# A change to a kernel

A Trainium2 kernel in raw Bass for eight cores. Each change is traced through the code before it is run; then its result is given, and at the end why.

## The inputs

From the reference program:

~~~python
kernel_name = 'mk_adaln_d1_jaxref_r4_1b4b87'
~~~

The reference program's inputs, by name, type and shape, before any split over the cores:

~~~text
L0_attn_x: float32 [8, 512, 512]
L0_attn_Wk: float32 [512, 512]
L0_attn_Wv: float32 [512, 512]
L0_attn_Wr: float32 [512, 512]
L0_attn_Wo: float32 [512, 512]
L0_attn_time_decay: float32 [16, 32]
L0_attn_time_first: float32 [16, 32]
L0_ffn_w_gate_up: float32 [4096, 512]
L0_ffn_w_proj: float32 [512, 2048]
L0_c: float32 [8, 512]
L0_wmod: float32 [512, 3072]
~~~

## The kernel

This version passes the check below. Parts that the changes do not touch are left out, as marked.

~~~python
import math
from contextlib import ExitStack
import concourse.bass as bass
from concourse import mybir
F32 = mybir.dt.float32
F32R = mybir.dt.float32r
BF16 = mybir.dt.bfloat16
ALU = mybir.AluOpType
ACT = mybir.ActivationFunctionType
CORES = 8
P = 128
T = 512
D = 512
HID = 2048
KD = D // P
TT = T // P
HALF = T // 2
GROUP = 64
NJ = HID // P
BLOCK = 1024
PIECE = 512
N_MOD = 6 * KD
RING_MOD = 4
RING_RAW = 3
RING_MORE = 4
RING_PROJ = 4
RING_GU = 6
RING_Q = 8
RING_SCALE = 4
RING_HID = 3
RING_SQ = 3
LN_EPS = 1e-5
DEN_EPS = 1e-6
W_MIN, W_MAX = math.exp(-10.0), math.exp(10.0)
RMS_EPS = 2.0 ** -23
SCALE_MIN = 1.0011717677116394e-08
SA = tuple(2 * k for k in range(KD))
CA = tuple(2 * k + 1 for k in range(KD))
GA, SB, CB, GB = (tuple(range(2 * KD + n * KD, 3 * KD + n * KD)) for n in range(4))
BLOCKS = [("gu", 0), ("gu", 1)]
for i in range(NJ // 2 - 1):
    BLOCKS += [("gu", 2 * i + 2), ("proj", i), ("gu", 2 * i + 3)]
BLOCKS += [("proj", NJ // 2 - 1)]
POSITION = {blk: q for q, blk in enumerate(BLOCKS)}
N_BLOCKS = len(BLOCKS)
ATTN_BLOCKS = 5
MORE_FROM = ATTN_BLOCKS + RING_RAW
LAST_BY_DMA = NJ - 5
PLACED = (0, 1, N_BLOCKS - 1)
PIECES = 3
MORE = 2
SINGLE = 3
N_PAIRS = (N_BLOCKS - SINGLE - 1) // 2
LAST_UNIT = SINGLE + N_PAIRS
PARTS_UNTIL = (4, 7, 10, 12, 14, 16, 18, 20, 22, 25, 27, 29, 31)
PIECES_BEFORE = 2 * (ATTN_BLOCKS + 1)
STEPS_BEFORE = 2 * (ATTN_BLOCKS + 1) + 1
GB_BESIDE = {4: GB[:1], 5: GB[1:2], 6: GB[2:3], 7: GB[3:]}
GATE_BESIDE = 10
CLAMP_BETWEEN = SINGLE + 4
SPLIT_FIRST = NJ - 3
POOL_OUT = (0, 1)
VECTOR_OUT = (2, 3)
SUM_BESIDE = 3
KVR_PARTS = [(c, ws) for c in (0, 1) for ws in (slice(0, 1), slice(1, 3))] + [(c, slice(0, 3)) for c in range(2, KD)]
T1_BANKS = (0, 1, 2, 7)
KVR_BANKS = ((3, 4, 5), (0, 1, 2))
Y_BANKS = (4, 5, 3, 6)
BCAST_BANK = 6
MEAN_BANK = 7
T2_BANKS = ((0, 1), (2, 3))
UP_BANKS = (4, 5, 6)
HOLD_BANKS = (6, 2)
C_BANK = 6
WARM_UP, WARM_UP_AGAIN = 70, 12
def attn_ffn_block(nc, x, c_row, wmod_t, w_kvr, w_o, blocks, decay_in, first_in, out):
# ... lines 77 to 79 left out
    with ExitStack() as ctx:
        def sem(name):
            return ctx.enter_context(nc.semaphore(name))
        def keep(name, shape, dt, stack=ctx):
            return stack.enter_context(nc.sbuf_tensor(name, shape, dt))
        bank = [ctx.enter_context(nc.psum_tensor(f"bank{n}", [P, PIECE], F32)) for n in range(8)]
# ... lines 86 to 96 left out
        q_sign_first = keep("q_sign_first", [P, 4, BLOCK], BF16)
        with ExitStack() as early:
            wo_raw = keep("wo_raw", [P, KD, D], F32, early)
        q_sign_last = keep("q_sign_last", [P, 2, BLOCK], BF16)
        sg = keep("sg", [P, 2, T], F32)
        with ExitStack() as early:
            keep("h_first", [P, 2, KD, T], F32, early)
            xn1 = keep("xn1", [P, TT, D], F32, early)
        with ExitStack() as early:
# ... lines 106 to 114 left out
        xn2 = keep("xn2", [P, TT, D], F32)
        h2f = keep("h2f", [P, KD, HALF], F32)
        hid_s = keep("hid_s", [P, RING_HID, 2, T], F32R)
        hid = keep("hid", [P, 2, T], F32)
        hid_sq = keep("hid_sq", [P, RING_SQ, T], F32)
        ssq = keep("ssq", [P, T], F32)
        gb_rows = keep("gb_rows", [P, D], F32)
        wq_gu = keep("wq_gu", [P, RING_GU, KD, 2, P], F32R)
        wmod_sb = keep("wmod_sb", [P, RING_MOD, 2, D], F32)
        xs = keep("xs", [P, TT, D], F32)
# ... lines 125 to 127 left out
        raw = keep("raw", [P, RING_RAW, BLOCK], F32)
        q_abs = keep("q_abs", [P, RING_Q, BLOCK], BF16)
        q_sign = keep("q_sign", [P, 2, BLOCK], BF16)
        q_scale = keep("q_scale", [P, RING_SCALE, BLOCK], BF16)
        q_mask = keep("q_mask", [P, 2, BLOCK], BF16)
        c_silu = keep("c_silu", [P, D], F32)
        ga_rows = keep("ga_rows", [P, D], F32)
        ident = keep("ident", [P, P], F32)
        ones = keep("ones", [P, P], F32)
        diag = keep("diag", [P, KD, P], F32)
        group_mean = keep("group_mean", [P, P], BF16)
        mod = keep("mod", [P, N_MOD], F32)
# ... lines 140 to 150 left out
        inv = keep("inv", [P, TT], F32)
# ... lines 152 to 154 left out
        wmod_in = [sem(f"wmod_in{i}") for i in range(RING_MOD)]
        kvr_in = [sem(f"kvr_in{n}") for n in range(len(KVR_PARTS))]
        wo_in = sem("wo_in")
# ... lines 158 to 164 left out
        c_ready = sem("c_ready")
        decay1 = sem("decay1")
        decay_ready = sem("decay_ready")
        mod_done = sem("mod_done")
        gate_step = sem("gate_step")
        diag_ready = sem("diag_ready")
        bcast_filled = sem("bcast_filled")
        bcast_read = sem("bcast_read")
# ... lines 173 to 197 left out
        num_done = sem("num_done")
        prod_done = sem("prod_done")
        rec_done = sem("rec_done")
        rwf_ready = sem("rwf_ready")
        wo_scaled = sem("wo_scaled")
        y_filled = sem("y_filled")
        x2_ready = sem("x2_ready")
        abs_ready = sem("abs_ready")
# ... lines 206 to 229 left out
        out_scaled = sem("out_scaled")
        vector_out_ready = sem("vector_out_ready")
        pool_out_ready = sem("pool_out_ready")
        def gu_place(j):
            return (j + 2) % RING_GU
        def wait_wq(engine, q):
            if q in PLACED:
                engine.wait_ge(placed, PLACED.index(q) + 1)
            else:
                rounds = len([b for b in range(q % RING_Q, q + 1, RING_Q) if b not in PLACED])
                engine.wait_ge(wq_landed[q % RING_Q], rounds * 16)
        def quantized_place(engine, q):
            kind, n = BLOCKS[q]
            if kind == "gu":
                if n >= RING_GU:
                    engine.wait_ge(up_filled, 2 * (n - RING_GU) + 2)
                return wq_gu[:, gu_place(n)].rearrange("p k g n -> p (k g n)")
            engine.wait_ge(kvr_filled, 3 * KD)
            if n >= RING_PROJ:
                engine.wait_ge(down_done, 2 * (n - RING_PROJ) + 2)
            return wq_proj[:, n % RING_PROJ].rearrange("p a n -> p (a n)")
# ... lines 251 to 260 left out
        def beside(j, first, count):
            return range(min(first + PIECES * j, count), min(first + PIECES * (j + 1), count))
        def pieces_beside(j):
            more = range(min(max(j - 2, 0), MORE), min(max(j - 1, 0), MORE))
            all_before = PIECES_BEFORE
            return range(min(all_before + PIECES * max(j - 1, 0) + more.start, 2 * N_BLOCKS),
                         min(all_before + PIECES * j + more.stop, 2 * N_BLOCKS))
        def unit_of(q):
            return q if q < SINGLE else min(SINGLE + (q - SINGLE) // 2, LAST_UNIT)
        def abs_block(q):
            return q_abs[:, (q + 1) % RING_Q]
# ... lines 272 to 283 left out
        def abs_unit(n):
            lo, hi = unit_range(n, RING_Q)
            return q_abs[:, lo:hi].rearrange("p a n -> p (a n)")
# ... lines 287 to 300 left out
                return q_mask.rearrange("p a n -> p (a n)")
            return q_mask[:, n % 2]
        def parts_beside(j):
            return range(PARTS_UNTIL[j - 1] if j else 1, PARTS_UNTIL[j]) if j < len(PARTS_UNTIL) else range(0)
        def columns_2_bank(n, k):
            return bank[T2_BANKS[n][k // 2]][:, (k % 2) * HALF:(k % 2 + 1) * HALF]
        def sq_sum(j):
            return (ssq, wv)[j % 2][:]
        def half_of(rows, k, n):
            return rows[:, k, n * HALF:(n + 1) * HALF]
        block = ctx.enter_context(nc.Block())
        @block.sync
        def _(sp):
            def load_wmod(i):
                if i >= RING_MOD:
                    sp.wait_ge(mod_done, 2 * (i - RING_MOD) + 2)
                sp.dma_start(wmod_sb[:, i % RING_MOD], wmod_v[i]).then_inc(wmod_in[i % RING_MOD], 16)
            def load_kvr(n):
                c, ws = KVR_PARTS[n]
                sp.dma_start(kvr_raw[:, c, ws], w_kvr[c][:, ws]).then_inc(kvr_in[n], 16)
            def load_raw(q):
                if MORE_FROM <= q < MORE_FROM + RING_MORE:
                    sp.wait_ge(kvr_filled, 3 * KD)
                elif q >= RING_RAW:
                    before = q - RING_RAW if q < MORE_FROM else q - RING_RAW - RING_MORE
# ... lines 326 to 368 left out
        def _(pe):
            def mean_of_groups(q, piece):
                pe.wait_ge(abs_ready, q + 1)
                if 2 * q + piece > 0:
                    pe.wait_ge(mean_read, 2 * q + piece)
                if (q, piece) == divmod(pieces_beside(GATE_BESIDE).start, 2):
                    pe.wait_ge(bcast_read, 2)
                nc.tensor.matmul(bank[MEAN_BANK][:], group_mean[:], abs_block(q)[:, piece * PIECE:(piece + 1) * PIECE],
                                 start=True, stop=True).then_inc(mean_filled, 1)
# ... lines 378 to 421 left out
            def rows_2(n):
                for t in (0, 1):
                    pe.wait_ge(xn2_ready, 2 * n + t + 1)
                    for k in range(KD):
                        into = bank[T2_BANKS[n][k // 2]]
                        col = (k % 2) * HALF + t * P
                        mm = nc.tensor.transpose(into[:, col:col + P], xn2[:, 2 * n + t, k * P:(k + 1) * P], ident[:])
                        if t == 1:
                            mm.then_inc(t2_filled, 1)
# ... lines 431 to 484 left out
            for c in range(1, KD):
                for w in range(3):
# ... lines 487 to 490 left out
                        mean_of_groups(0, 0)
                    if (c, w) == (2, 0):
                        mean_of_groups(0, 1)
                        broadcast_gate(0, BCAST_BANK)
                    if c == 2 and w > 0:
                        mean_of_groups(1, w - 1)
            pe.wait_ge(exp_ready, KD - 1)
            pe.wait_ge(er_ready, KD - 1)
            pe.wait_ge(wv_ready, KD - 1)
            pe.wait_ge(bcast_read, 1)
            for c in range(KD):
                pe.wait_ge(wo_scaled, c + 1)
                pe.wait_ge(rwf_ready, c + 1)
                for t in range(TT):
                    project(t, c)
                if c == 1:
                    mean_of_groups(2, 0)
                if c == 2:
                    mean_of_groups(2, 1)
            mean_of_groups(3, 0)
            mean_of_groups(3, 1)
            rows_2(0)
            mean_of_groups(4, 0)
            pe.wait_ge(x2_ready, 2)
            first_tiles(0, 0)
            mean_of_groups(4, 1)
            first_tiles(0, 1)
            rows_2(1)
            mean_of_groups(5, 0)
            first_tiles(1, 0)
            first_tiles(1, 1)
            mean_of_groups(5, 1)
            for j in range(NJ):
                pieces = [divmod(p, 2) for p in pieces_beside(j)]
                sooner = 1 if j < 2 else 0
# ... lines 526 to 563 left out
        def _(act):
            def magnitude(q):
                act.wait_ge(raw_in[raw_place(q)], raw_round(q) * 16)
                if q >= RING_Q:
                    wait_wq(act, q - RING_Q)
                nc.scalar.activation(abs_block(q), raw_block(q), ACT.Abs).then_inc(abs_ready, 1)
            def sign_of(q):
                if q == 0:
                    act.wait_ge(kvr_filled, 3)
                    act.wait_ge(h_lo_ready, KD)
                if q == ATTN_BLOCKS:
                    act.wait_ge(y_filled, TT)
                nc.scalar.activation(sign_block(q), raw_block(q), ACT.Sign).then_inc(sign_ready, 1)
            def abs_and_sign(q):
                magnitude(q)
                sign_of(q)
            def take_mean(q, piece):
                act.wait_ge(mean_filled, 2 * q + piece + 1)
                if q >= RING_SCALE and piece == 0:
                    act.wait_ge(value_ready, unit_of(q - RING_SCALE) + 1)
                nc.scalar.activation(q_scale[:, (q + 1) % RING_SCALE, piece * PIECE:(piece + 1) * PIECE],
                                     bank[MEAN_BANK][:], ACT.Copy).then_inc(mean_read, 1)
            def split_hi(n):
                c, ws = KVR_PARTS[n]
                act.wait_ge(kvr_in[n], 16)
                nc.scalar.activation(kvr_hi[:, c, ws], kvr_raw[:, c, ws], ACT.Copy).then_inc(kvr_hi_ready, 1)
            def take_gate(n, rows, into):
                act.wait_ge(bcast_filled, n + 1)
                nc.scalar.activation(rows[:], bank[into][:], ACT.Copy).then_inc(bcast_read, 1)
            act.wait_ge(consts, 5)
            act.wait_ge(c_in, 16)
            nc.scalar.activation(c_one[:], c_one[:], ACT.Silu).then_inc(silu_c, 1)
            act.wait_ge(c_filled, 1)
            nc.scalar.activation(c_silu[:], bank[C_BANK][:], ACT.Copy).then_inc(c_ready, 1)
            nc.scalar.activation(silu_table[:], minus_half[:, 0:1], ACT.Exp)
            def columns(k):
# ... lines 600 to 619 left out
            def exp_k(c):
                act.wait_ge(kvr_filled, 3 * c + 1)
                if c >= 2:
                    act.wait_ge(wv_ready, c - 1)
                nc.scalar.activation(kw[:, c % 2, :], bank[KVR_BANKS[c % 2][0]][:], ACT.Exp).then_inc(exp_ready, 1)
            def exp_r(c):
                act.wait_ge(kvr_filled, 3 * c + 2)
                if c >= 2:
                    act.wait_ge(prod_done, c - 1)
                e = er[:, c % 2, :]
                nc.scalar.activation(e, bank[KVR_BANKS[c % 2][1]][:], ACT.Exp, scale=-1.0).then_inc(er_ready, 1)
                act.wait_ge(er_ready, c + 1)
                nc.scalar.activation(e, e, ACT.Copy, bias=1.0).then_inc(er1_ready, 1)
            def diagonals(n, cols):
                act.wait_ge(gate_step, 4 * n + 4)
                if n > 0:
                    act.wait_ge(bcast_filled, n)
                for k in range(KD):
                    nc.scalar.activation(diag[:, k, :], ident[:], ACT.Copy,
                                         scale=mod[:, cols[k]:cols[k] + 1]).then_inc(diag_ready, 1)
            exp_k(0)
            split_hi(2)
            split_hi(3)
            exp_r(0)
            split_hi(4)
            exp_k(1)
            exp_r(1)
            abs_and_sign(0)
            split_hi(5)
            take_mean(0, 0)
            diagonals(0, GA)
            exp_k(2)
            take_mean(0, 1)
            take_gate(0, ga_rows, BCAST_BANK)
            abs_and_sign(1)
            exp_r(2)
            take_mean(1, 0)
            take_mean(1, 1)
            abs_and_sign(2)
            exp_k(3)
            exp_r(3)
            abs_and_sign(3)
            abs_and_sign(4)
            magnitude(5)
            take_mean(2, 0)
            magnitude(6)
            take_mean(2, 1)
            nc.scalar.activation(silu_table[:], decay[:, 0:1], ACT.Silu)
            def columns_2(n, k, out, done):
                act.wait_ge(t2_filled, n * KD + 2 * (k // 2) + 2)
                act.wait_ge(mod_done, CB[k] + 1)
                nc.scalar.activation(out, columns_2_bank(n, k), ACT.Identity, scale=mod[:, CB[k]:CB[k] + 1],
                                     bias=mod[:, SB[k]:SB[k] + 1]).then_inc(done, 1)
            def normalize_half(n):
                act.wait_ge(shift_ready, n + 1)
                for t in (2 * n, 2 * n + 1):
                    nc.scalar.activation(xn2[:, t, :], xs[:, t], ACT.Identity, scale=rstd[:, TT + t:TT + t + 1],
                                         bias=shift[:, t:t + 1]).then_inc(xn2_ready, 1)
            take_mean(3, 0)
            take_mean(3, 1)
            for n in range(2):
                normalize_half(n)
                if n == 0:
                    take_mean(4, 0)
                else:
                    sign_of(5)
                for k in range(KD):
                    columns_2(n, k, half_of(h2[:, 0], k, n), h2_hi_ready)
                for k in range(KD):
                    if n > 0:
                        act.wait_ge(h2_lo_ready, k + 1)
                    columns_2(n, k, h2f[:, k, :], h2f_ready)
                if n == 0:
                    take_mean(4, 1)
            take_mean(5, 0)
            def split_hid(j):
                act.wait_ge(hid_ready, j + 1)
                if j >= RING_HID:
                    act.wait_ge(down_done, j - RING_HID + 1)
                nc.scalar.activation(hid_s[:, j % RING_HID, 0, :], hid[:, j % 2, :], ACT.Copy).then_inc(hi_ready, 1)
            def square(j):
                if j == 1:
                    act.wait_ge(num_done, KD)
                before = j - RING_SQ
                if 2 <= before <= LAST_BY_DMA:
# ... lines 705 to 709 left out
            def weight_step(u):
                (sign_of if u % 2 else magnitude)(u // 2)
            for j in range(NJ):
# ... lines 713 to 717 left out
                if j >= 2:
                    act.wait_ge(hid_ready, j - 1)
                nc.scalar.activation(sg[:, j % 2, :], bank[UP_BANKS[2 * j % 3]][:], ACT.Silu).then_inc(silu_ready, 1)
                if j == 0:
                    take_mean(ATTN_BLOCKS, 1)
                    take_mean(ATTN_BLOCKS + 1, 0)
                if j == GATE_BESIDE:
                    take_gate(1, gb_rows, MEAN_BANK)
                for q, piece in pieces[0:1] if j > 1 else ():
                    take_mean(q, piece)
                for u in steps[0:1]:
                    weight_step(u)
                if j == 0:
                    take_mean(ATTN_BLOCKS + 1, 1)
                for q, piece in pieces[1:2] if j != 1 else ():
                    take_mean(q, piece)
                if j == GATE_BESIDE - 1:
                    diagonals(1, GB)
# ... lines 736 to 750 left out
        def _(dve):
# ... lines 752 to 759 left out
            def variance(lo, hi):
                for s in range(lo, hi):
                    dve.wait_ge(ln_stats, s + 1)
                    nc.vector.bn_aggr(ln_mv[:, s, :], ln_st[:, s, :]).then_inc(ln_step, 1)
                dve.wait_ge(ln_step, hi)
                nc.vector.tensor_scalar(ln_ve[:, lo:hi], ln_mv[:, lo:hi, 1], LN_EPS, None, ALU.add).then_inc(ln_var, 1)
            def normalize(s, dst, rows):
                nc.vector.tensor_scalar(dst, rows, ln_mv[:, s, 0:1], rstd[:, s:s + 1],
                                        ALU.subtract, ALU.mult).then_inc(xn_ready, 1)
            def modulation(n, start=0.0):
                dve.wait_ge(wmod_in[n // 2 % RING_MOD], (n // 2 // RING_MOD + 1) * 16)
                w = wmod_sb[:, n // 2 % RING_MOD, n % 2, :]
                nc.vector.tensor_tensor_reduce(w, w, c_silu[:], 1.0, start, ALU.mult, ALU.add,
                                               mod[:, n:n + 1]).then_inc(mod_done, 1)
            def clamp(n, cols, step):
                gate, s = mod[:, cols[0]:cols[-1] + 1], sign[:, n, :]
                if step == 0:
                    dve.wait_ge(mod_done, cols[-1] + 1)
                    nc.vector.tensor_scalar(s, gate, 0.0, 2.0, ALU.is_ge, ALU.mult).then_inc(gate_step, 1)
                elif step == 1:
                    dve.wait_ge(gate_step, 4 * n + 1)
                    nc.vector.tensor_scalar(s, s, -1.0, None, ALU.add).then_inc(gate_step, 1)
                elif step == 2:
                    dve.wait_ge(gate_step, 4 * n + 2)
                    nc.vector.tensor_tensor(gate, gate, s, ALU.mult).then_inc(gate_step, 1)
                else:
                    dve.wait_ge(gate_step, 4 * n + 3)
                    nc.vector.scalar_tensor_tensor(out=gate, in0=gate, scalar=0.25, in1=s, op0=ALU.max,
                                                   op1=ALU.mult).then_inc(gate_step, 1)
            def last_block(n):
                return n if n < SINGLE else min(SINGLE + 2 * (n - SINGLE) + 1, N_BLOCKS - 1)
            def clamp_scale(n):
                dve.wait_ge(mean_read, 2 * last_block(n) + 2)
                nc.vector.tensor_scalar(scale_unit(n), scale_unit(n), SCALE_MIN, None, ALU.max).then_inc(scale_ready, 1)
            def rest(n):
                dve.wait_ge(scale_ready, n + 1)
                nc.vector.tensor_tensor(scale_unit(n), scale_unit(n), abs_unit(n), ALU.subtract).then_inc(rest_ready, 1)
            def edge(n):
                dve.wait_ge(rest_ready, n + 1)
                nc.vector.tensor_tensor(mask_unit(n), scale_unit(n), abs_unit(n), ALU.is_lt).then_inc(mask_ready, 1)
            def value(n):
                dve.wait_ge(rest_ready, n + 1)
                nc.vector.tensor_tensor(abs_unit(n), abs_unit(n), scale_unit(n), ALU.add).then_inc(value_ready, 1)
            def mask(n):
                dve.wait_ge(mask_ready, n + 1)
                dve.wait_ge(value_ready, n + 1)
                nc.vector.tensor_tensor(abs_unit(n), abs_unit(n), mask_unit(n), ALU.mult).then_inc(masked, 1)
            def signed(n):
                dve.wait_ge(masked, n + 1)
                dve.wait_ge(sign_ready, last_block(n) + 1)
                nc.vector.tensor_tensor(abs_unit(n), abs_unit(n), sign_unit(n), ALU.mult).then_inc(signed_ready, 1)
            def signed_in_place(n):
                dst = quantized_place(dve, last_block(n))
                dve.wait_ge(masked, n + 1)
                dve.wait_ge(sign_ready, last_block(n) + 1)
                nc.vector.tensor_tensor(dst, abs_unit(n), sign_unit(n), ALU.mult).then_inc(placed, 1)
            def quantize_part(u):
                pair, third = divmod(u, 3)
# ... lines 818 to 821 left out
                        clamp_scale(n)
                    signed(n - 1)
                elif third == 1:
                    if SINGLE < n < CLAMP_BETWEEN:
                        clamp_scale(n)
                    if n > SINGLE:
                        rest(n)
                else:
                    edge(n)
                    value(n)
# ... lines 832 to 854 left out
            def clip(c):
                k_w = kw[:, c % 2, :]
                dve.wait_ge(exp_ready, c + 1)
                nc.vector.tensor_scalar(k_w, k_w, W_MIN, W_MAX, ALU.max, ALU.min).then_inc(clip_done, 1)
            def first_weight(c):
                k_w = kw[:, c % 2, :]
                dve.wait_ge(clip_done, c + 1)
                nc.vector.tensor_tensor(k_w[:, 0:1], k_w[:, 0:1], first[:, c:c + 1], ALU.mult).then_inc(first_done, 1)
            def den_scan(c):
                dve.wait_ge(first_done, c + 1)
                if c >= 2:
                    dve.wait_ge(rwf_ready, c - 1)
                nc.vector.tensor_tensor_scan(den[:, c % 2, :], decay[:, c:c + 1].to_broadcast([P, T]), kw[:, c % 2, :], 0.0,
                                             ALU.mult, ALU.add).then_inc(den_done, 1)
            def weighted(c):
                dve.wait_ge(kvr_filled, 3 * c + 3)
                dve.wait_ge(first_done, c + 1)
                if c >= 1:
                    dve.wait_ge(num_done, c)
                nc.vector.tensor_tensor(wv[:], bank[KVR_BANKS[c % 2][2]][:], kw[:, c % 2, :], ALU.mult).then_inc(wv_ready, 1)
            def num_scan(c):
                dve.wait_ge(wv_ready, c + 1)
                nc.vector.tensor_tensor_scan(num[:, c % 2, :], decay[:, c:c + 1].to_broadcast([P, T]), wv[:], 0.0,
                                             ALU.mult, ALU.add).then_inc(num_done, 1)
            def with_gate(c):
                d = den[:, c % 2, :]
                dve.wait_ge(er1_ready, c + 1)
                dve.wait_ge(den_done, c + 1)
                nc.vector.scalar_tensor_tensor(out=d, in0=d, scalar=DEN_EPS, in1=er[:, c % 2, :], op0=ALU.add,
                                               op1=ALU.mult).then_inc(prod_done, 1)
            def inverse(c):
                d = den[:, c % 2, :]
                dve.wait_ge(prod_done, c + 1)
                nc.vector.reciprocal(d, d).then_inc(rec_done, 1)
            def quotient(c):
                dve.wait_ge(rec_done, c + 1)
                dve.wait_ge(num_done, c + 1)
                nc.vector.tensor_tensor(rw[:, c, :], num[:, c % 2, :], den[:, c % 2, :], ALU.mult).then_inc(rwf_ready, 1)
            clip(0)
            split_kvr_lo(2)
            first_weight(0)
            den_scan(0)
            split_kvr_lo(3)
            with_gate(0)
            inverse(0)
            weighted(0)
            modulation(GA[0])
            num_scan(0)
            modulation(GA[1])
            quotient(0)
            modulation(GA[2])
            modulation(GA[3])
            clamp(0, GA, 0)
            clip(1)
            clamp(0, GA, 1)
            first_weight(1)
            clamp(0, GA, 2)
            den_scan(1)
            clamp(0, GA, 3)
            weighted(1)
            with_gate(1)
            num_scan(1)
            inverse(1)
            clip(2)
            quotient(1)
            first_weight(2)
            modulation(SB[0])
            den_scan(2)
            modulation(SB[1])
            with_gate(2)
            modulation(SB[2])
            inverse(2)
            weighted(2)
            clip(3)
            num_scan(2)
            first_weight(3)
            quotient(2)
            den_scan(3)
            weighted(3)
            with_gate(3)
            num_scan(3)
            inverse(3)
            quotient(3)
            clamp_scale(0)
            rest(0)
            edge(0)
            value(0)
            def residual(t):
                dve.wait_ge(y_filled, t + 1)
                nc.vector.tensor_tensor(xs[:, t], bank[Y_BANKS[t]][:], xs[:, t], ALU.add).then_inc(x2_ready, 1)
            def stats_2(t):
                dve.wait_ge(x2_ready, t + 1)
                row_stats(TT + t, xs[:, t])
            def row_shift(n):
                dve.wait_ge(ln_rstd, 3 + n)
                rows = slice(TT + 2 * n, TT + 2 * n + 2)
                nc.vector.scalar_tensor_tensor(out=shift[:, 2 * n:2 * n + 2], in0=ln_mv[:, rows, 0], scalar=-1.0,
                                               in1=rstd[:, rows], op0=ALU.mult, op1=ALU.mult).then_inc(shift_ready, 1)
            def split_h2_lo(n):
                for k in range(KD):
                    dve.wait_ge(h2_hi_ready, n * KD + k + 1)
                    dve.wait_ge(h2f_ready, n * KD + k + 1)
                    nc.vector.tensor_tensor(half_of(h2[:, 1], k, n), h2f[:, k, :], half_of(h2[:, 0], k, n).bitcast(F32),
                                            ALU.subtract).then_inc(h2_lo_ready, 1)
            clamp_scale(1)
            modulation(SB[3])
            rest(1)
            edge(1)
            residual(0)
            residual(1)
            stats_2(0)
            stats_2(1)
            variance(TT, TT + 2)
            mask(0)
            modulation(CB[0], 1.0)
            row_shift(0)
            modulation(CB[1], 1.0)
            signed_in_place(0)
            value(1)
            modulation(CB[2], 1.0)
            mask(1)
            modulation(CB[3], 1.0)
            residual(2)
            residual(3)
            stats_2(2)
            stats_2(3)
            variance(TT + 2, 2 * TT)
            split_h2_lo(0)
            row_shift(1)
            signed_in_place(1)
            clamp_scale(2)
            rest(2)
            clamp_scale(3)
            edge(2)
            value(2)
            mask(2)
            split_h2_lo(1)
            signed(2)
            rest(3)
            def split_hid_lo(j):
                dve.wait_ge(hi_ready, j + 1)
                nc.vector.tensor_tensor(hid_s[:, j % RING_HID, 1, :], hid[:, j % 2, :],
                                        hid_s[:, j % RING_HID, 0, :].bitcast(F32), ALU.subtract).then_inc(lo_ready, 1)
# ... lines 998 to 1040 left out
            join_square(NJ - 1)
            def scale_out(t):
                dve.wait_ge(out_filled, t + 1)
                nc.vector.scalar_tensor_tensor(out=xn2[:, t, :], in0=bank[t][:], scalar=inv[:, t:t + 1], in1=gb_rows[:],
                                               op0=ALU.mult, op1=ALU.mult).then_inc(out_scaled, 1)
            def add_residual(t):
                dve.wait_ge(out_scaled, t + 1)
                nc.vector.tensor_tensor(xs[:, t], xn2[:, t, :], xs[:, t], ALU.add).then_inc(vector_out_ready, 1)
            dve.wait_ge(ssq_filled, 1)
            nc.vector.tensor_scalar(ms[:], bank[MEAN_BANK][:, 0:TT], 1.0 / HID, RMS_EPS,
                                    ALU.mult, ALU.add).then_inc(ms_ready, 1)
            dve.wait_ge(bcast_read, 2)
            dve.wait_ge(inv_ready, 1)
            scale_out(0)
# ... lines 1055 to 1060 left out
        def _(pool):
# ... lines 1062 to 1065 left out
            def root(call, lo, hi):
                pool.wait_ge(ln_var, call + 1)
                nc.gpsimd.tensor_tensor(rstd[:, lo:hi], ln_ve[:, lo:hi], minus_half[:, 0:hi - lo],
                                        ALU.pow).then_inc(ln_rstd, 1)
            def split_lo(n):
                c, ws = KVR_PARTS[n]
                pool.wait_ge(kvr_hi_ready, n - 1)
                nc.gpsimd.tensor_tensor(kvr_lo[:, c, ws], kvr_raw[:, c, ws], kvr_hi[:, c, ws].bitcast(F32),
                                        ALU.subtract).then_inc(kvr_lo_ready, 1)
            def widen(q):
                dst = quantized_place(pool, q)
                pool.wait_ge(signed_ready, unit_of(q) - 1)
                nc.gpsimd.dma_start(dst, abs_block(q)).then_inc(wq_landed[q % RING_Q], 16)
            pool.wait_ge(consts, 5)
            root(0, 0, 2)
            root(1, 2, TT)
            pool.wait_ge(prod_done, 1)
            split_lo(4)
            pool.wait_ge(prod_done, 2)
            split_lo(5)
            pool.wait_ge(wo_in, 16)
            pool.wait_ge(bcast_read, 1)
            for k in range(KD):
                pool.wait_ge(prod_done, 3 + k // 3)
                nc.gpsimd.tensor_tensor(wo_raw[:, k, :], wo_raw[:, k, :], ga_rows[:], ALU.mult).then_inc(wo_scaled, 1)
            root(2, TT, TT + 2)
            root(3, TT + 2, 2 * TT)
            def add_squares(j):
                pool.wait_ge(sq_ready, j + 1)
                if j >= 4:
                    pool.wait_ge(sq_added[j % 2], (j // 2 - 1) * 16)
                nc.gpsimd.dma_start(sq_sum(j), hid_sq[:, j % RING_SQ, :], accum_op=ALU.add).then_inc(sq_added[j % 2], 16)
            widen(2)
            for j in range(NJ):
                for u in parts_beside(j):
                    if u % 3 == 0:
                        widen(SINGLE + 2 * (u // 3 - 1))
                        widen(SINGLE + 2 * (u // 3 - 1) + 1)
                if 2 < j <= LAST_BY_DMA + 1:
                    add_squares(j - 1)
            pool.wait_ge(ms_ready, 1)
            nc.gpsimd.tensor_tensor(inv[:], ms[:], minus_half[:], ALU.pow).then_inc(inv_ready, 1)
            for t in POOL_OUT:
                pool.wait_ge(out_scaled, t + 1)
                nc.gpsimd.tensor_tensor(xs[:, t], xn2[:, t, :], xs[:, t], ALU.add).then_inc(pool_out_ready, 1)
def kernel(L0_attn_x, L0_attn_Wk, L0_attn_Wv, L0_attn_Wr, L0_attn_Wo, L0_attn_time_decay, L0_attn_time_first,
# ... lines 1112 to 1134 left out
    args = [nc.dram_tensor(n, a.shape, mybir.dt.from_np(a.dtype), kind="ExternalInput").ap()
            for n, a in per_core[0].items()]
    out = nc.dram_tensor("out", (T, D), F32, kind="ExternalOutput").ap()
# ... lines 1138 to 1141 left out
~~~

## The check

Each version is built for the chip and then run in the instruction-level simulator with its race detector on. The run must end, and the outputs must be finite and agree with the reference within bounds. A version can fail by a data race, a semaphore race, a deadlock, NaN or inf, wrong values, a read of memory that it has not written, or a refusal by the build. The simulator fills memory that was never written with NaN and refuses most reads of bytes that still belong to an earlier tile.

## Change 1, to the kernel above

~~~diff
--- before.py
+++ after.py
@@ -37,6 +37,7 @@
 SA = tuple(2 * k for k in range(KD))
 CA = tuple(2 * k + 1 for k in range(KD))
 GA, SB, CB, GB = (tuple(range(2 * KD + n * KD, 3 * KD + n * KD)) for n in range(4))
+SUMMED = GA + SB
 BLOCKS = [("gu", 0), ("gu", 1)]
 for i in range(NJ // 2 - 1):
     BLOCKS += [("gu", 2 * i + 2), ("proj", i), ("gu", 2 * i + 3)]
@@ -52,9 +53,10 @@
 SINGLE = 3
 N_PAIRS = (N_BLOCKS - SINGLE - 1) // 2
 LAST_UNIT = SINGLE + N_PAIRS
-PARTS_UNTIL = (4, 7, 10, 12, 14, 16, 18, 20, 22, 25, 27, 29, 31)
-PIECES_BEFORE = 2 * (ATTN_BLOCKS + 1)
-STEPS_BEFORE = 2 * (ATTN_BLOCKS + 1) + 1
+PARTS_BEFORE = 4
+PARTS_UNTIL = (7, 9, 11, 13, 15, 17, 19, 21, 23, 25, 27, 29, 31)
+PIECES_BEFORE = 14
+STEPS_BEFORE = 16
 GB_BESIDE = {4: GB[:1], 5: GB[1:2], 6: GB[2:3], 7: GB[3:]}
 GATE_BESIDE = 10
 CLAMP_BETWEEN = SINGLE + 4
@@ -97,8 +99,8 @@
         q_sign_first = keep("q_sign_first", [P, 4, BLOCK], BF16)
         with ExitStack() as early:
             wo_raw = keep("wo_raw", [P, KD, D], F32, early)
-        q_sign_last = keep("q_sign_last", [P, 2, BLOCK], BF16)
         sg = keep("sg", [P, 2, T], F32)
+        hid = keep("hid", [P, 2, T], F32)
         with ExitStack() as early:
             keep("h_first", [P, 2, KD, T], F32, early)
             xn1 = keep("xn1", [P, TT, D], F32, early)
@@ -115,10 +117,8 @@
         xn2 = keep("xn2", [P, TT, D], F32)
         h2f = keep("h2f", [P, KD, HALF], F32)
         hid_s = keep("hid_s", [P, RING_HID, 2, T], F32R)
-        hid = keep("hid", [P, 2, T], F32)
         hid_sq = keep("hid_sq", [P, RING_SQ, T], F32)
         ssq = keep("ssq", [P, T], F32)
-        gb_rows = keep("gb_rows", [P, D], F32)
         wq_gu = keep("wq_gu", [P, RING_GU, KD, 2, P], F32R)
         wmod_sb = keep("wmod_sb", [P, RING_MOD, 2, D], F32)
         xs = keep("xs", [P, TT, D], F32)
@@ -128,10 +128,11 @@
         raw = keep("raw", [P, RING_RAW, BLOCK], F32)
         q_abs = keep("q_abs", [P, RING_Q, BLOCK], BF16)
         q_sign = keep("q_sign", [P, 2, BLOCK], BF16)
+        q_sign_last = keep("q_sign_last", [P, 2, BLOCK], BF16)
         q_scale = keep("q_scale", [P, RING_SCALE, BLOCK], BF16)
         q_mask = keep("q_mask", [P, 2, BLOCK], BF16)
         c_silu = keep("c_silu", [P, D], F32)
-        ga_rows = keep("ga_rows", [P, D], F32)
+        gate_rows = keep("gate_rows", [P, D], F32)
         ident = keep("ident", [P, P], F32)
         ones = keep("ones", [P, P], F32)
         diag = keep("diag", [P, KD, P], F32)
@@ -166,6 +167,8 @@
         decay1 = sem("decay1")
         decay_ready = sem("decay_ready")
         mod_done = sem("mod_done")
+        mod_product = sem("mod_product")
+        mod_sum = sem("mod_sum")
         gate_step = sem("gate_step")
         diag_ready = sem("diag_ready")
         bcast_filled = sem("bcast_filled")
@@ -199,6 +202,7 @@
         prod_done = sem("prod_done")
         rec_done = sem("rec_done")
         rwf_ready = sem("rwf_ready")
+        rw_last_ready = sem("rw_last_ready")
         wo_scaled = sem("wo_scaled")
         y_filled = sem("y_filled")
         x2_ready = sem("x2_ready")
@@ -230,6 +234,11 @@
         out_scaled = sem("out_scaled")
         vector_out_ready = sem("vector_out_ready")
         pool_out_ready = sem("pool_out_ready")
+        def wait_mod(engine, n):
+            if n in SUMMED:
+                engine.wait_ge(mod_sum, SUMMED.index(n) + 1)
+            else:
+                engine.wait_ge(mod_done, n + 1 - len([m for m in SUMMED if m < n]))
         def gu_place(j):
             return (j + 2) % RING_GU
         def wait_wq(engine, q):
@@ -301,7 +310,7 @@
                 return q_mask.rearrange("p a n -> p (a n)")
             return q_mask[:, n % 2]
         def parts_beside(j):
-            return range(PARTS_UNTIL[j - 1] if j else 1, PARTS_UNTIL[j]) if j < len(PARTS_UNTIL) else range(0)
+            return range(PARTS_UNTIL[j - 1] if j else PARTS_BEFORE, PARTS_UNTIL[j]) if j < len(PARTS_UNTIL) else range(0)
         def columns_2_bank(n, k):
             return bank[T2_BANKS[n][k // 2]][:, (k % 2) * HALF:(k % 2 + 1) * HALF]
         def sq_sum(j):
@@ -313,7 +322,7 @@
         def _(sp):
             def load_wmod(i):
                 if i >= RING_MOD:
-                    sp.wait_ge(mod_done, 2 * (i - RING_MOD) + 2)
+                    wait_mod(sp, 2 * (i - RING_MOD) + 1)
                 sp.dma_start(wmod_sb[:, i % RING_MOD], wmod_v[i]).then_inc(wmod_in[i % RING_MOD], 16)
             def load_kvr(n):
                 c, ws = KVR_PARTS[n]
@@ -491,35 +500,39 @@
                         mean_of_groups(0, 0)
                     if (c, w) == (2, 0):
                         mean_of_groups(0, 1)
+                    if (c, w) == (2, 1):
+                        mean_of_groups(1, 0)
                         broadcast_gate(0, BCAST_BANK)
-                    if c == 2 and w > 0:
-                        mean_of_groups(1, w - 1)
+                    if (c, w) == (2, 2):
+                        mean_of_groups(1, 1)
+                    if c == 3 and w > 0:
+                        mean_of_groups(2, w - 1)
             pe.wait_ge(exp_ready, KD - 1)
             pe.wait_ge(er_ready, KD - 1)
             pe.wait_ge(wv_ready, KD - 1)
             pe.wait_ge(bcast_read, 1)
             for c in range(KD):
                 pe.wait_ge(wo_scaled, c + 1)
-                pe.wait_ge(rwf_ready, c + 1)
+                if c < KD - 1:
+                    pe.wait_ge(rwf_ready, c + 1)
+                else:
+                    pe.wait_ge(rw_last_ready, 1)
                 for t in range(TT):
                     project(t, c)
-                if c == 1:
-                    mean_of_groups(2, 0)
-                if c == 2:
-                    mean_of_groups(2, 1)
-            mean_of_groups(3, 0)
-            mean_of_groups(3, 1)
+                if c < KD - 1:
+                    mean_of_groups(3 + c // 2, c % 2)
+            mean_of_groups(4, 1)
+            mean_of_groups(5, 0)
             rows_2(0)
-            mean_of_groups(4, 0)
+            mean_of_groups(5, 1)
             pe.wait_ge(x2_ready, 2)
             first_tiles(0, 0)
-            mean_of_groups(4, 1)
+            mean_of_groups(6, 0)
             first_tiles(0, 1)
             rows_2(1)
-            mean_of_groups(5, 0)
+            mean_of_groups(6, 1)
             first_tiles(1, 0)
             first_tiles(1, 1)
-            mean_of_groups(5, 1)
             for j in range(NJ):
                 pieces = [divmod(p, 2) for p in pieces_beside(j)]
                 sooner = 1 if j < 2 else 0
@@ -571,8 +584,6 @@
                 if q == 0:
                     act.wait_ge(kvr_filled, 3)
                     act.wait_ge(h_lo_ready, KD)
-                if q == ATTN_BLOCKS:
-                    act.wait_ge(y_filled, TT)
                 nc.scalar.activation(sign_block(q), raw_block(q), ACT.Sign).then_inc(sign_ready, 1)
             def abs_and_sign(q):
                 magnitude(q)
@@ -587,8 +598,14 @@
                 c, ws = KVR_PARTS[n]
                 act.wait_ge(kvr_in[n], 16)
                 nc.scalar.activation(kvr_hi[:, c, ws], kvr_raw[:, c, ws], ACT.Copy).then_inc(kvr_hi_ready, 1)
+            def sum_modulation(n):
+                act.wait_ge(mod_product, SUMMED.index(n) + 1)
+                w = wmod_sb[:, n // 2 % RING_MOD, n % 2, :]
+                nc.scalar.activation(w, w, ACT.Copy, accum_out=mod[:, n:n + 1]).then_inc(mod_sum, 1)
             def take_gate(n, rows, into):
                 act.wait_ge(bcast_filled, n + 1)
+                if n > 0:
+                    act.wait_ge(wo_scaled, KD)
                 nc.scalar.activation(rows[:], bank[into][:], ACT.Copy).then_inc(bcast_read, 1)
             act.wait_ge(consts, 5)
             act.wait_ge(c_in, 16)
@@ -643,31 +660,48 @@
             exp_r(0)
             split_hi(4)
             exp_k(1)
+            sum_modulation(GA[0])
+            sum_modulation(GA[1])
             exp_r(1)
+            sum_modulation(GA[2])
             abs_and_sign(0)
+            sum_modulation(GA[3])
             split_hi(5)
             take_mean(0, 0)
             diagonals(0, GA)
             exp_k(2)
             take_mean(0, 1)
-            take_gate(0, ga_rows, BCAST_BANK)
             abs_and_sign(1)
             exp_r(2)
             take_mean(1, 0)
+            take_gate(0, gate_rows, BCAST_BANK)
+            abs_and_sign(2)
             take_mean(1, 1)
-            abs_and_sign(2)
+            sum_modulation(SB[0])
+            sum_modulation(SB[1])
             exp_k(3)
+            abs_and_sign(3)
             exp_r(3)
-            abs_and_sign(3)
+            take_mean(2, 0)
             abs_and_sign(4)
+            take_mean(2, 1)
+            sum_modulation(SB[2])
+            sum_modulation(SB[3])
             magnitude(5)
-            take_mean(2, 0)
+            take_mean(3, 0)
+            sign_of(5)
             magnitude(6)
-            take_mean(2, 1)
+            take_mean(3, 1)
+            sign_of(6)
+            magnitude(7)
+            take_mean(4, 0)
+            sign_of(7)
+            take_mean(4, 1)
             nc.scalar.activation(silu_table[:], decay[:, 0:1], ACT.Silu)
             def columns_2(n, k, out, done):
                 act.wait_ge(t2_filled, n * KD + 2 * (k // 2) + 2)
-                act.wait_ge(mod_done, CB[k] + 1)
+                wait_mod(act, SB[k])
+                wait_mod(act, CB[k])
                 nc.scalar.activation(out, columns_2_bank(n, k), ACT.Identity, scale=mod[:, CB[k]:CB[k] + 1],
                                      bias=mod[:, SB[k]:SB[k] + 1]).then_inc(done, 1)
             def normalize_half(n):
@@ -675,14 +709,12 @@
                 for t in (2 * n, 2 * n + 1):
                     nc.scalar.activation(xn2[:, t, :], xs[:, t], ACT.Identity, scale=rstd[:, TT + t:TT + t + 1],
                                          bias=shift[:, t:t + 1]).then_inc(xn2_ready, 1)
-            take_mean(3, 0)
-            take_mean(3, 1)
             for n in range(2):
                 normalize_half(n)
                 if n == 0:
-                    take_mean(4, 0)
+                    take_mean(5, 0)
                 else:
-                    sign_of(5)
+                    take_mean(6, 0)
                 for k in range(KD):
                     columns_2(n, k, half_of(h2[:, 0], k, n), h2_hi_ready)
                 for k in range(KD):
@@ -690,8 +722,7 @@
                         act.wait_ge(h2_lo_ready, k + 1)
                     columns_2(n, k, h2f[:, k, :], h2f_ready)
                 if n == 0:
-                    take_mean(4, 1)
-            take_mean(5, 0)
+                    take_mean(5, 1)
             def split_hid(j):
                 act.wait_ge(hid_ready, j + 1)
                 if j >= RING_HID:
@@ -719,16 +750,13 @@
                     act.wait_ge(hid_ready, j - 1)
                 nc.scalar.activation(sg[:, j % 2, :], bank[UP_BANKS[2 * j % 3]][:], ACT.Silu).then_inc(silu_ready, 1)
                 if j == 0:
-                    take_mean(ATTN_BLOCKS, 1)
-                    take_mean(ATTN_BLOCKS + 1, 0)
+                    take_mean(6, 1)
                 if j == GATE_BESIDE:
-                    take_gate(1, gb_rows, MEAN_BANK)
+                    take_gate(1, gate_rows, MEAN_BANK)
                 for q, piece in pieces[0:1] if j > 1 else ():
                     take_mean(q, piece)
                 for u in steps[0:1]:
                     weight_step(u)
-                if j == 0:
-                    take_mean(ATTN_BLOCKS + 1, 1)
                 for q, piece in pieces[1:2] if j != 1 else ():
                     take_mean(q, piece)
                 if j == GATE_BESIDE - 1:
@@ -774,7 +802,7 @@
             def clamp(n, cols, step):
                 gate, s = mod[:, cols[0]:cols[-1] + 1], sign[:, n, :]
                 if step == 0:
-                    dve.wait_ge(mod_done, cols[-1] + 1)
+                    wait_mod(dve, cols[-1])
                     nc.vector.tensor_scalar(s, gate, 0.0, 2.0, ALU.is_ge, ALU.mult).then_inc(gate_step, 1)
                 elif step == 1:
                     dve.wait_ge(gate_step, 4 * n + 1)
@@ -809,6 +837,9 @@
                 dve.wait_ge(sign_ready, last_block(n) + 1)
                 nc.vector.tensor_tensor(abs_unit(n), abs_unit(n), sign_unit(n), ALU.mult).then_inc(signed_ready, 1)
             def signed_in_place(n):
+                if n == 0:
+                    dve.wait_ge(rwf_ready, KD - 1)
+                    dve.wait_ge(rw_last_ready, 1)
                 dst = quantized_place(dve, last_block(n))
                 dve.wait_ge(masked, n + 1)
                 dve.wait_ge(sign_ready, last_block(n) + 1)
@@ -822,10 +853,9 @@
                         clamp_scale(n)
                     signed(n - 1)
                 elif third == 1:
-                    if SINGLE < n < CLAMP_BETWEEN:
+                    if n < CLAMP_BETWEEN:
                         clamp_scale(n)
-                    if n > SINGLE:
-                        rest(n)
+                    rest(n)
                 else:
                     edge(n)
                     value(n)
@@ -889,7 +919,7 @@
             def quotient(c):
                 dve.wait_ge(rec_done, c + 1)
                 dve.wait_ge(num_done, c + 1)
-                nc.vector.tensor_tensor(rw[:, c, :], num[:, c % 2, :], den[:, c % 2, :], ALU.mult).then_inc(rwf_ready, 1)
+                nc.vector.tensor_tensor(rw[:, c, :], num[:, c % 2, :], den[:, c % 2, :], ALU.mult).then_inc(rw_last_ready, 1)
             clip(0)
             split_kvr_lo(2)
             first_weight(0)
@@ -898,47 +928,51 @@
             with_gate(0)
             inverse(0)
             weighted(0)
-            modulation(GA[0])
             num_scan(0)
-            modulation(GA[1])
-            quotient(0)
-            modulation(GA[2])
-            modulation(GA[3])
+            clip(1)
+            first_weight(1)
+            den_scan(1)
+            with_gate(1)
+            weighted(1)
             clamp(0, GA, 0)
-            clip(1)
+            num_scan(1)
             clamp(0, GA, 1)
-            first_weight(1)
             clamp(0, GA, 2)
-            den_scan(1)
             clamp(0, GA, 3)
-            weighted(1)
-            with_gate(1)
-            num_scan(1)
             inverse(1)
             clip(2)
-            quotient(1)
+            clamp_scale(0)
             first_weight(2)
-            modulation(SB[0])
+            rest(0)
             den_scan(2)
-            modulation(SB[1])
+            edge(0)
             with_gate(2)
-            modulation(SB[2])
+            value(0)
             inverse(2)
             weighted(2)
+            mask(0)
+            num_scan(2)
             clip(3)
-            num_scan(2)
+            clamp_scale(1)
             first_weight(3)
-            quotient(2)
+            rest(1)
             den_scan(3)
+            edge(1)
+            with_gate(3)
+            value(1)
             weighted(3)
-            with_gate(3)
+            mask(1)
             num_scan(3)
             inverse(3)
+            clamp_scale(2)
             quotient(3)
-            clamp_scale(0)
-            rest(0)
-            edge(0)
-            value(0)
+            rest(2)
+            signed_in_place(0)
+            edge(2)
+            signed_in_place(1)
+            value(2)
+            clamp_scale(3)
+            mask(2)
             def residual(t):
                 dve.wait_ge(y_filled, t + 1)
                 nc.vector.tensor_tensor(xs[:, t], bank[Y_BANKS[t]][:], xs[:, t], ALU.add).then_inc(x2_ready, 1)
@@ -956,41 +990,30 @@
                     dve.wait_ge(h2f_ready, n * KD + k + 1)
                     nc.vector.tensor_tensor(half_of(h2[:, 1], k, n), h2f[:, k, :], half_of(h2[:, 0], k, n).bitcast(F32),
                                             ALU.subtract).then_inc(h2_lo_ready, 1)
-            clamp_scale(1)
-            modulation(SB[3])
-            rest(1)
-            edge(1)
+            signed(2)
+            rest(3)
             residual(0)
             residual(1)
             stats_2(0)
             stats_2(1)
             variance(TT, TT + 2)
-            mask(0)
             modulation(CB[0], 1.0)
+            modulation(CB[1], 1.0)
             row_shift(0)
-            modulation(CB[1], 1.0)
-            signed_in_place(0)
-            value(1)
             modulation(CB[2], 1.0)
-            mask(1)
             modulation(CB[3], 1.0)
+            edge(3)
             residual(2)
             residual(3)
             stats_2(2)
             stats_2(3)
             variance(TT + 2, 2 * TT)
+            value(3)
             split_h2_lo(0)
             row_shift(1)
-            signed_in_place(1)
-            clamp_scale(2)
-            rest(2)
-            clamp_scale(3)
-            edge(2)
-            value(2)
-            mask(2)
+            mask(3)
+            signed(3)
             split_h2_lo(1)
-            signed(2)
-            rest(3)
             def split_hid_lo(j):
                 dve.wait_ge(hi_ready, j + 1)
                 nc.vector.tensor_tensor(hid_s[:, j % RING_HID, 1, :], hid[:, j % 2, :],
@@ -1041,7 +1064,7 @@
             join_square(NJ - 1)
             def scale_out(t):
                 dve.wait_ge(out_filled, t + 1)
-                nc.vector.scalar_tensor_tensor(out=xn2[:, t, :], in0=bank[t][:], scalar=inv[:, t:t + 1], in1=gb_rows[:],
+                nc.vector.scalar_tensor_tensor(out=xn2[:, t, :], in0=bank[t][:], scalar=inv[:, t:t + 1], in1=gate_rows[:],
                                                op0=ALU.mult, op1=ALU.mult).then_inc(out_scaled, 1)
             def add_residual(t):
                 dve.wait_ge(out_scaled, t + 1)
@@ -1076,18 +1099,41 @@
                 dst = quantized_place(pool, q)
                 pool.wait_ge(signed_ready, unit_of(q) - 1)
                 nc.gpsimd.dma_start(dst, abs_block(q)).then_inc(wq_landed[q % RING_Q], 16)
+            def product(n):
+                pool.wait_ge(c_ready, 1)
+                pool.wait_ge(wmod_in[n // 2 % RING_MOD], (n // 2 // RING_MOD + 1) * 16)
+                w = wmod_sb[:, n // 2 % RING_MOD, n % 2, :]
+                nc.gpsimd.tensor_tensor(w, w, c_silu[:], ALU.mult).then_inc(mod_product, 1)
+            def quotient(c):
+                pool.wait_ge(rec_done, c + 1)
+                pool.wait_ge(num_done, c + 1)
+                nc.gpsimd.tensor_tensor(rw[:, c, :], num[:, c % 2, :], den[:, c % 2, :], ALU.mult).then_inc(rwf_ready, 1)
+            def scale_wo(k):
+                pool.wait_ge(wo_in, 16)
+                pool.wait_ge(bcast_read, 1)
+                nc.gpsimd.tensor_tensor(wo_raw[:, k, :], wo_raw[:, k, :], gate_rows[:], ALU.mult).then_inc(wo_scaled, 1)
             pool.wait_ge(consts, 5)
             root(0, 0, 2)
             root(1, 2, TT)
             pool.wait_ge(prod_done, 1)
             split_lo(4)
+            product(GA[0])
+            product(GA[1])
+            quotient(0)
+            product(GA[2])
+            product(GA[3])
             pool.wait_ge(prod_done, 2)
             split_lo(5)
-            pool.wait_ge(wo_in, 16)
-            pool.wait_ge(bcast_read, 1)
-            for k in range(KD):
-                pool.wait_ge(prod_done, 3 + k // 3)
-                nc.gpsimd.tensor_tensor(wo_raw[:, k, :], wo_raw[:, k, :], ga_rows[:], ALU.mult).then_inc(wo_scaled, 1)
+            quotient(1)
+            product(SB[0])
+            product(SB[1])
+            scale_wo(0)
+            scale_wo(1)
+            quotient(2)
+            scale_wo(2)
+            product(SB[2])
+            product(SB[3])
+            scale_wo(3)
             root(2, TT, TT + 2)
             root(3, TT + 2, 2 * TT)
             def add_squares(j):
@@ -1096,6 +1142,8 @@
                     pool.wait_ge(sq_added[j % 2], (j // 2 - 1) * 16)
                 nc.gpsimd.dma_start(sq_sum(j), hid_sq[:, j % RING_SQ, :], accum_op=ALU.add).then_inc(sq_added[j % 2], 16)
             widen(2)
+            widen(3)
+            widen(4)
             for j in range(NJ):
                 for u in parts_beside(j):
                     if u % 3 == 0:
~~~

### Trace

1. The diff, in order.
 - Constants: `SUMMED`, `PARTS_BEFORE = 4`, a new `PARTS_UNTIL`, `PIECES_BEFORE` 12 to 14, `STEPS_BEFORE` 13 to 16.
 - Buffers: `hid` takes the old place of `q_sign_last` beside `sg`; `q_sign_last` moves next to `q_sign`; `ga_rows` and `gb_rows` become `gate_rows`.
 - Semaphores: `mod_product`, `mod_sum`, `rw_last_ready`; helper `wait_mod`.
 - SP: `load_wmod` waits through `wait_mod`.
 - PE: the means (bank 7) are issued earlier, through (6,1), before the FFN loop.
 - ACT: `sum_modulation`, earlier signs and means, a guard in `take_gate`, and fewer means at `j == 0`.
 - DVE: GA and SB products and three quotients leave; quantizing moves earlier.
 - Pool: `product`, `quotient`, `scale_wo`, `widen(3)`, `widen(4)`.

2. Space. `gb_rows` (2048 bytes per partition) goes. `sg` + `hid` is 4096 + 4096, the 8192 of the freed `wo_raw`, as `q_sign_last` + `sg` was. `q_sign_last` then takes a fresh 4096. Net growth is small and the total cannot be formed.

3. Could `hid` be written while PE still reads `wo_raw`? The first `hid` follows `silu_ready`, which follows up tiles that PE issues after the projections. The Trainium skill's TensorE page says matmuls complete in program order. Closed. The removed `act.wait_ge(y_filled, TT)` guarded the old place of `q_sign_last`, which no longer lies over `wo_raw`.

4. Could sign slots be reused too early? There are 4 + 2 + 2 = 8 of them; `sign_block` is left out. Blocks 0 to 7 fit one round, and for q >= 8 `magnitude` first waits `wait_wq(act, q - RING_Q)`. Closed as far as printed.

5. `gate_rows`: Pool reads it in `scale_wo`; ACT rewrites it at j = 10 after `act.wait_ge(wo_scaled, KD)`. Pool gives four increments. `scale_out` waits `bcast_read` 2. Closed.

6. `wait_mod`: GA = 8..11, SB = 12..15, CB = 16..19. For n = 16 it gives mod_done 17 - 8 = 9; for n = 12, mod_sum 5. Load 8 reuses slot 0 after `wait_mod(sp, 9)`, mod_sum 2. The product is in-place SBUF on Pool, the sum SBUF on ACT with an accumulator output; both are legal. SP's issue order is left out.

7. Recurrence. Pool raises `rwf_ready` for c = 0, 1, 2; DVE raises `rw_last_ready` for c = 3, so each has one producer. `den_scan(2)` waits rwf 1 and `den_scan(3)` rwf 2, and `num_scan` of the same c follows on DVE. So `num` and `den` are not overwritten under a Pool quotient. `signed_in_place(0)` waits 3 and 1. Closed.

8. Is there a cycle in the attention phase? ACT `sum_modulation(GA[3])` needs Pool `product(GA[3])`, behind `quotient(0)`, behind DVE `num_scan(0)`, which precedes `clamp(0, GA, 0)`. `split_lo(5)` needs prod_done 2, from `with_gate(1)` ahead of the clamps. PE's c = 3 needs `scale_wo(3)` and DVE `quotient(3)`; the latter stands behind `clamp_scale(2)`, mean_read 6, which ACT reaches after mean (2,1). No cycle in printed lines.

9. PE means before the FFN loop: (0,0) to (2,1) make six; `mean_of_groups(3 + c // 2, c % 2)` gives (3,0), (3,1), (4,0); then (4,1), (5,0), (5,1), (6,0), (6,1). That is 14, equal to `PIECES_BEFORE`. ACT takes (0,0) to (4,1), then (5,0), (5,1), (6,0), and (6,1) at `j == 0`: also 14. Ring waits: `take_mean(6, 0)` needs value_ready 3, and `value(2)` is issued before the residuals.

10. The FFN loop's means. `pieces_beside(0)` is range(14, 14), empty. `pieces_beside(1)`: `more` is empty, so range(14, 17): (7,0), (7,1), (8,0). For j = 2 it is range(17, 21), from (8,1). For j = 3, range(21, 25).

11. Who on ACT takes (7,0) and (7,1)? The printed lines are `for q, piece in pieces[0:1] if j > 1 else ():` and `for q, piece in pieces[1:2] if j != 1 else ():`. At j = 1 both are empty. At j = 0 the list is empty, and the hand-written block now holds only `take_mean(6, 1)`.

12. Is the skip at j = 1 made up in left-out lines? The old version answers. There `pieces_beside(1)` was range(12, 15): (6,0), (6,1), (7,0). The first two were taken by hand at j = 0, as `take_mean(ATTN_BLOCKS + 1, 0)` and `take_mean(ATTN_BLOCKS + 1, 1)`. That is why j = 1 skips indices 0 and 1. Had an unseen line also taken them at j = 1, the passing version would have read these means twice and raised `mean_read` by two too many. The unseen lines are unchanged, so they can only take index 2 onward there. The change removes the two hand-written takes of the j = 1 list, shifts the list by two, and keeps both skips.

13. Consequence. After (6,1), mean_read is 14. PE issues mean (7,0): `pe.wait_ge(mean_read, 2 * q + piece)` asks 14, met, and mean_filled becomes 15. Mean (7,1) asks mean_read 15. ACT's next take can at earliest be (8,0), which waits mean_filled 17. PE needs an ACT read for 15, ACT needs two more PE fills. Neither moves. PE is in order, so later tiles stop too; DVE's `clamp_scale(5)` asks mean_read 2*8+2 = 18 and stops as well.

14. Remaining places. `PARTS_BEFORE = 4` covers `signed(2)`, `rest(3)`, `edge(3)`/`value(3)` and `mask(3)`/`signed(3)`; the latter two feed `widen(3)` and `widen(4)` through signed_ready 2. `clamp_scale(4)` asks 14, met at j = 0. `STEPS_BEFORE = 16` matches eight magnitudes and eight signs. No earlier fault appears.

15. Weighing: the attention phase and the buffer moves hold where printed. The lost takes of (7,0) and (7,1) leave PE waiting for mean_read 15 and ACT for mean_filled 17, on every schedule. The forecast is a deadlock at j = 1 of the FFN loop; what doubt remains lies in the omitted loop lines.

Verdict before the run: it deadlocks (chance of passing: 12 in 100).

### Result

The version deadlocked.

~~~text
DeadlockException: Deadlock detected!
simulate(): machine quiescent with 7 timeline(s) still parked — deadlock:
  Core 0: PE waits for ACT, ACT waits for PE.
  Core 0: PE is stuck at I-554 (Matmult, kernel.py:385): mean_read (Sem176) is 14 and must be >= 15. ACT I-1355 (Activation, kernel.py:595) would add 1, but comes 1 instruction after I-1354, where ACT is stuck; 31 more instructions would add to it.
  Core 0: ACT is stuck at I-1354 (EventSemaphore, just before kernel.py:595): mean_filled (Sem175) is 15 and must be >= 17. PE I-554 (Matmult, kernel.py:385) would add 1, but PE is stuck at it; 32 more instructions would add to it.
  Core 0: DVE is stuck at I-1894 (EventSemaphore, just before kernel.py:1040): up_filled (Sem192) is 3 and must be >= 4. PE I-564 (Matmult, kernel.py:447) would add 1, but comes 9 instructions after I-554, where PE is stuck; 28 more instructions would add to it.
  Core 0: SP is stuck at I-119 (DMACopy, kernel.py:336): sign_ready (Sem174) is 10 and must be >= 11. ACT I-1359 (Activation, kernel.py:587) would add 1, but comes 4 instructions after I-1354, where ACT is stuck; 13 more instructions would add to it.
  Core 0: PL is stuck at I-2253 (DMACopy, kernel.py:1101): signed_ready (Sem182) is 3 and must be >= 4. DVE I-1916 (TensorTensor, kernel.py:838) would add 1, but comes 13 instructions after I-1894, where DVE is stuck; 7 more instructions would add to it.
~~~

## Trying a fix

Step 13 found this: PE at I-554 is mean (7,1), asking mean_read 15 against 14; ACT at I-1354 is `take_mean(8, 0)`, asking mean_filled 17 against 15. ACT must take (7,0) and (7,1) at `j == 0`, where the old version took (6,0) and (6,1).

~~~diff
--- before.py
+++ after.py
@@ -751,5 +751,6 @@
                 nc.scalar.activation(sg[:, j % 2, :], bank[UP_BANKS[2 * j % 3]][:], ACT.Silu).then_inc(silu_ready, 1)
                 if j == 0:
-                    take_mean(6, 1)
+                    take_mean(ATTN_BLOCKS + 1, 1)
+                    take_mean(ATTN_BLOCKS + 2, 0)
                 if j == GATE_BESIDE:
                     take_gate(1, gate_rows, MEAN_BANK)
@@ -758,4 +759,6 @@
                 for u in steps[0:1]:
                     weight_step(u)
+                if j == 0:
+                    take_mean(ATTN_BLOCKS + 2, 1)
                 for q, piece in pieces[1:2] if j != 1 else ():
                     take_mean(q, piece)
~~~

The sixteen takes by the end of `j == 0` match PE's order again, two pieces later than before; `magnitude(7)` and `value(3)` are already issued. The risk is a hidden fault: `parts_beside(1)` now reaches `clamp_scale(5)`, which asks mean_read 18, and piece (8,1) belongs to j = 2. That likely works if the omitted loop lines put the DVE's product ahead of its parts, but PE's order there is unseen. Chance of passing: 66 in 100.

The patched version passed the check.

The pass confirms that ACT had to take (7,0) and (7,1). The patch cures the fault: it supplies the two missing reads, adds no wait but those inside `take_mean` (mean_filled 15 and 16, value_ready 4) and gives up nothing of the change. The forecast's worry over `clamp_scale(5)` rested on left-out loop lines; the run shows no deadlock there, but not the order of those lines. The two hunks were not run apart, and the patched version was not run on a chip.

## Why change 1 failed

The rule, from the code: every group mean that PE writes to bank 7 needs its own read, in order, because PE waits for the read of one piece before it fills the next.

Before the change, the hand-written takes of (6,0) and (6,1) at j = 0 covered exactly the two pieces that ACT skips at j = 1.

A chip would likely hang too: the Trainium skill's page on debugging hangs names unsatisfiable semaphore waits as a cause.

The trace in hindsight. The forecast of a deadlock was right, and steps 11 to 13 decided it.

Step 13 misplaces DVE: "DVE's `clamp_scale(5)` asks mean_read 2*8+2 = 18 and stops as well". The message has DVE stuck at up_filled, 3 against 4.

Step 2 says "Net growth is small", but it does not count the old place that `hid` gives up. One 2048-byte rows buffer goes, `hid` gives up 4096 bytes and `q_sign_last` takes 4096, so the printed lines net minus 2048.

Steps 4, 6 and 8 leaned on left-out lines. Step 12 inferred from the old lists what unseen lines could take, and the 17 in the message agrees with it. The patched version passed, so neither the attention phase nor the buffer moves held a second fault that the check finds.

To carry over. When a change moves the start of a fill list shared by a producer and a consumer, list by index what each side handles on the first trips, including every skip guard and hand-written take that paired with it.
